# Pairing the embedding transposes and pacing the gathers in a raw-semaphore DLRM bilinear-tower kernel

A Trainium2 kernel in raw Bass, reviewed for correctness before it was run.

## The reference

~~~python
import numpy as np
import jax
import jax.numpy as jnp
def _softmax(x, axis=-1):
    return jax.nn.softmax(x, axis=axis)
def _gelu(x):
    return jax.nn.gelu(x, approximate=True)
def _silu(x):
    return jax.nn.silu(x)
def _sigmoid(x):
    return jax.nn.sigmoid(x)
def _layernorm(x, axis=-1, eps=1e-05):
    m = jnp.mean(x, axis=axis, keepdims=True)
    v = jnp.var(x, axis=axis, keepdims=True)
    return (x - m) / jnp.sqrt(v + eps)
def _scatter_add(tgt, idx, src, axis=0):
    return tgt.at[idx].add(src)
def _segment_sum(src, seg, n):
    return jax.ops.segment_sum(src, seg, n)
kernel_name = 'mk_dlrm_tower_d1_rec_r8_edc466'
def setup_inputs(seed: int=0):
    np.random.seed(seed)
    _w = jnp.asarray
    def _rec_inputs():
        import jax
        import jax.numpy as jnp
        _tk = jax.random.key(seed)
        dense_ctx = jax.random.normal(jax.random.fold_in(_tk, 190), (2048, 16), jnp.float32)
        ids = jnp.stack([jax.random.randint(jax.random.fold_in(_tk, 200 + f), (2048,), 0, v, jnp.int32) for f, v in enumerate([12500, 1000, 12500, 1250, 1250, 12500, 12500, 12500, 1250, 1000, 12500, 12500, 1000, 1250, 125000, 12500, 12500, 1250, 12500, 1250, 1000, 125000, 1000, 12500, 1250, 1000, 12500, 1000, 1250, 12500, 12500, 12500])], axis=1)
        tbl_0 = 0.05 * jax.random.normal(jax.random.fold_in(_tk, 500 + 0), (12500, 64), jnp.float32)
        tbl_1 = 0.05 * jax.random.normal(jax.random.fold_in(_tk, 500 + 1), (1000, 64), jnp.float32)
        tbl_2 = 0.05 * jax.random.normal(jax.random.fold_in(_tk, 500 + 2), (12500, 64), jnp.float32)
        tbl_3 = 0.05 * jax.random.normal(jax.random.fold_in(_tk, 500 + 3), (1250, 64), jnp.float32)
        tbl_4 = 0.05 * jax.random.normal(jax.random.fold_in(_tk, 500 + 4), (1250, 64), jnp.float32)
        tbl_5 = 0.05 * jax.random.normal(jax.random.fold_in(_tk, 500 + 5), (12500, 64), jnp.float32)
        tbl_6 = 0.05 * jax.random.normal(jax.random.fold_in(_tk, 500 + 6), (12500, 64), jnp.float32)
        tbl_7 = 0.05 * jax.random.normal(jax.random.fold_in(_tk, 500 + 7), (12500, 64), jnp.float32)
        tbl_8 = 0.05 * jax.random.normal(jax.random.fold_in(_tk, 500 + 8), (1250, 64), jnp.float32)
        tbl_9 = 0.05 * jax.random.normal(jax.random.fold_in(_tk, 500 + 9), (1000, 64), jnp.float32)
        tbl_10 = 0.05 * jax.random.normal(jax.random.fold_in(_tk, 500 + 10), (12500, 64), jnp.float32)
        tbl_11 = 0.05 * jax.random.normal(jax.random.fold_in(_tk, 500 + 11), (12500, 64), jnp.float32)
        tbl_12 = 0.05 * jax.random.normal(jax.random.fold_in(_tk, 500 + 12), (1000, 64), jnp.float32)
        tbl_13 = 0.05 * jax.random.normal(jax.random.fold_in(_tk, 500 + 13), (1250, 64), jnp.float32)
        tbl_14 = 0.05 * jax.random.normal(jax.random.fold_in(_tk, 500 + 14), (125000, 64), jnp.float32)
        tbl_15 = 0.05 * jax.random.normal(jax.random.fold_in(_tk, 500 + 15), (12500, 64), jnp.float32)
        tbl_16 = 0.05 * jax.random.normal(jax.random.fold_in(_tk, 500 + 16), (12500, 64), jnp.float32)
        tbl_17 = 0.05 * jax.random.normal(jax.random.fold_in(_tk, 500 + 17), (1250, 64), jnp.float32)
        tbl_18 = 0.05 * jax.random.normal(jax.random.fold_in(_tk, 500 + 18), (12500, 64), jnp.float32)
        tbl_19 = 0.05 * jax.random.normal(jax.random.fold_in(_tk, 500 + 19), (1250, 64), jnp.float32)
        tbl_20 = 0.05 * jax.random.normal(jax.random.fold_in(_tk, 500 + 20), (1000, 64), jnp.float32)
        tbl_21 = 0.05 * jax.random.normal(jax.random.fold_in(_tk, 500 + 21), (125000, 64), jnp.float32)
        tbl_22 = 0.05 * jax.random.normal(jax.random.fold_in(_tk, 500 + 22), (1000, 64), jnp.float32)
        tbl_23 = 0.05 * jax.random.normal(jax.random.fold_in(_tk, 500 + 23), (12500, 64), jnp.float32)
        tbl_24 = 0.05 * jax.random.normal(jax.random.fold_in(_tk, 500 + 24), (1250, 64), jnp.float32)
        tbl_25 = 0.05 * jax.random.normal(jax.random.fold_in(_tk, 500 + 25), (1000, 64), jnp.float32)
        tbl_26 = 0.05 * jax.random.normal(jax.random.fold_in(_tk, 500 + 26), (12500, 64), jnp.float32)
        tbl_27 = 0.05 * jax.random.normal(jax.random.fold_in(_tk, 500 + 27), (1000, 64), jnp.float32)
        tbl_28 = 0.05 * jax.random.normal(jax.random.fold_in(_tk, 500 + 28), (1250, 64), jnp.float32)
        tbl_29 = 0.05 * jax.random.normal(jax.random.fold_in(_tk, 500 + 29), (12500, 64), jnp.float32)
        tbl_30 = 0.05 * jax.random.normal(jax.random.fold_in(_tk, 500 + 30), (12500, 64), jnp.float32)
        tbl_31 = 0.05 * jax.random.normal(jax.random.fold_in(_tk, 500 + 31), (12500, 64), jnp.float32)
        _rk = jax.random.fold_in(_tk, 7)
        W_top1 = 0.0606339 * jax.random.normal(jax.random.fold_in(_tk, 801), (272, 512), jnp.float32)
        W_top2 = 0.0441942 * jax.random.normal(jax.random.fold_in(_tk, 802), (512, 256), jnp.float32)
        W_top3 = 0.0625 * jax.random.normal(jax.random.fold_in(_tk, 803), (256, 1), jnp.float32)
        b_top1 = jnp.zeros((512,), jnp.float32)
        b_top2 = jnp.zeros((256,), jnp.float32)
        return (dense_ctx, ids, tbl_0, tbl_1, tbl_2, tbl_3, tbl_4, tbl_5, tbl_6, tbl_7, tbl_8, tbl_9, tbl_10, tbl_11, tbl_12, tbl_13, tbl_14, tbl_15, tbl_16, tbl_17, tbl_18, tbl_19, tbl_20, tbl_21, tbl_22, tbl_23, tbl_24, tbl_25, tbl_26, tbl_27, tbl_28, tbl_29, tbl_30, tbl_31, W_top1, b_top1, W_top2, b_top2, W_top3)
    dense_ctx, ids, tbl_0, tbl_1, tbl_2, tbl_3, tbl_4, tbl_5, tbl_6, tbl_7, tbl_8, tbl_9, tbl_10, tbl_11, tbl_12, tbl_13, tbl_14, tbl_15, tbl_16, tbl_17, tbl_18, tbl_19, tbl_20, tbl_21, tbl_22, tbl_23, tbl_24, tbl_25, tbl_26, tbl_27, tbl_28, tbl_29, tbl_30, tbl_31, W_top1, b_top1, W_top2, b_top2, W_top3 = _rec_inputs()
    def _L0_rec_setup():
        import jax, jax.numpy as jnp
        import numpy as np
        EMB_DIM = 64
        NUM_FIELDS = 32
        NUM_PAIRS = NUM_FIELDS * (NUM_FIELDS - 1) // 2
        D1 = 256
        BATCH = 256
        key = jax.random.key(seed)
        k1, k2, k3 = jax.random.split(key, 3)
        feat_emb = jax.random.normal(k1, (BATCH, NUM_FIELDS, EMB_DIM), dtype=jnp.float32)
        lim_k = float(np.sqrt(6.0 / (EMB_DIM + EMB_DIM)))
        kernel = jax.random.uniform(k2, (EMB_DIM, NUM_PAIRS, EMB_DIM), minval=-lim_k, maxval=lim_k, dtype=jnp.float32)
        lim_w = float(np.sqrt(6.0 / (NUM_PAIRS + D1)))
        W = jax.random.uniform(k3, (D1, NUM_PAIRS), minval=-lim_w, maxval=lim_w, dtype=jnp.float32)
        b = jnp.zeros((D1,), dtype=jnp.float32)
        return {'feat_emb': feat_emb, 'kernel': kernel, 'W': W, 'b': b}
    _L0_rec_all = _L0_rec_setup()
    _L0_rec_in = {k: v for k, v in _L0_rec_all.items() if k in ('kernel', 'W', 'b')}
    del _L0_rec_all
    return {'dense_ctx': dense_ctx, 'ids': ids, 'tbl_0': tbl_0, 'tbl_1': tbl_1, 'tbl_2': tbl_2, 'tbl_3': tbl_3, 'tbl_4': tbl_4, 'tbl_5': tbl_5, 'tbl_6': tbl_6, 'tbl_7': tbl_7, 'tbl_8': tbl_8, 'tbl_9': tbl_9, 'tbl_10': tbl_10, 'tbl_11': tbl_11, 'tbl_12': tbl_12, 'tbl_13': tbl_13, 'tbl_14': tbl_14, 'tbl_15': tbl_15, 'tbl_16': tbl_16, 'tbl_17': tbl_17, 'tbl_18': tbl_18, 'tbl_19': tbl_19, 'tbl_20': tbl_20, 'tbl_21': tbl_21, 'tbl_22': tbl_22, 'tbl_23': tbl_23, 'tbl_24': tbl_24, 'tbl_25': tbl_25, 'tbl_26': tbl_26, 'tbl_27': tbl_27, 'tbl_28': tbl_28, 'tbl_29': tbl_29, 'tbl_30': tbl_30, 'tbl_31': tbl_31, 'W_top1': W_top1, 'b_top1': b_top1, 'W_top2': W_top2, 'b_top2': b_top2, 'W_top3': W_top3, 'L0_rec_kernel': _L0_rec_in['kernel'], 'L0_rec_W': _L0_rec_in['W'], 'L0_rec_b': _L0_rec_in['b']}
def reference(dense_ctx, ids, tbl_0, tbl_1, tbl_2, tbl_3, tbl_4, tbl_5, tbl_6, tbl_7, tbl_8, tbl_9, tbl_10, tbl_11, tbl_12, tbl_13, tbl_14, tbl_15, tbl_16, tbl_17, tbl_18, tbl_19, tbl_20, tbl_21, tbl_22, tbl_23, tbl_24, tbl_25, tbl_26, tbl_27, tbl_28, tbl_29, tbl_30, tbl_31, W_top1, b_top1, W_top2, b_top2, W_top3, L0_rec_kernel, L0_rec_W, L0_rec_b):
    import jax
    import jax.numpy as jnp
    def _L0_rec_ref(feat_emb, kernel, W, b):
        import jax, jax.numpy as jnp
        import numpy as np
        EMB_DIM = 64
        NUM_FIELDS = 32
        NUM_PAIRS = NUM_FIELDS * (NUM_FIELDS - 1) // 2
        D1 = 256
        BATCH = 256
        num_fields = feat_emb.shape[1]
        rows, cols = np.triu_indices(num_fields, k=1)
        p = feat_emb[:, rows, :]
        q = feat_emb[:, cols, :]
        pij = jnp.einsum('bpe,dpe,bpd->bp', p, kernel, q)
        return pij @ W.T + b
    e = jnp.stack([tbl_0[ids[:, 0]], tbl_1[ids[:, 1]], tbl_2[ids[:, 2]], tbl_3[ids[:, 3]], tbl_4[ids[:, 4]], tbl_5[ids[:, 5]], tbl_6[ids[:, 6]], tbl_7[ids[:, 7]], tbl_8[ids[:, 8]], tbl_9[ids[:, 9]], tbl_10[ids[:, 10]], tbl_11[ids[:, 11]], tbl_12[ids[:, 12]], tbl_13[ids[:, 13]], tbl_14[ids[:, 14]], tbl_15[ids[:, 15]], tbl_16[ids[:, 16]], tbl_17[ids[:, 17]], tbl_18[ids[:, 18]], tbl_19[ids[:, 19]], tbl_20[ids[:, 20]], tbl_21[ids[:, 21]], tbl_22[ids[:, 22]], tbl_23[ids[:, 23]], tbl_24[ids[:, 24]], tbl_25[ids[:, 25]], tbl_26[ids[:, 26]], tbl_27[ids[:, 27]], tbl_28[ids[:, 28]], tbl_29[ids[:, 29]], tbl_30[ids[:, 30]], tbl_31[ids[:, 31]]], axis=1)
    z = _L0_rec_ref(e, L0_rec_kernel, L0_rec_W, L0_rec_b)
    z = z.reshape(z.shape[0], -1)
    h = jnp.concatenate([z, dense_ctx], axis=1)
    h = jnp.maximum(h @ W_top1 + b_top1, 0.0)
    h = jnp.maximum(h @ W_top2 + b_top2, 0.0)
    y = h @ W_top3
    return y
_drawn_inputs = setup_inputs
def setup_inputs(seed=0):
    import zlib
    import numpy as np
    out = dict(_drawn_inputs(seed))
    spreads = {'b_top1': (0.0, 0.1), 'b_top2': (0.0, 0.1), 'L0_rec_b': (0.0, 0.1)}
    factors = {'tbl_0': 3.315,
     'tbl_1': 3.028,
     'tbl_2': 3.277,
     'tbl_3': 3.129,
     'tbl_4': 3.495,
     'tbl_5': 3.306,
     'tbl_6': 3.106,
     'tbl_7': 3.179,
     'tbl_8': 3.274,
     'tbl_9': 2.909,
     'tbl_10': 3.265,
     'tbl_11': 3.041,
     'tbl_12': 3.141,
     'tbl_13': 3.235,
     'tbl_14': 3.106,
     'tbl_15': 3.204,
     'tbl_16': 3.382,
     'tbl_17': 3.158,
     'tbl_18': 3.296,
     'tbl_19': 2.921,
     'tbl_20': 3.072,
     'tbl_21': 3.363,
     'tbl_22': 3.569,
     'tbl_23': 2.911,
     'tbl_24': 3.365,
     'tbl_25': 2.944,
     'tbl_26': 3.168,
     'tbl_27': 3.373,
     'tbl_28': 3.32,
     'tbl_29': 3.346,
     'tbl_30': 3.191,
     'tbl_31': 3.218}
    for name, (base, spread) in spreads.items():
        noise = np.random.default_rng([zlib.crc32(name.encode()), seed]).standard_normal(out[name].shape)
        drawn = base * np.exp(spread * noise) if base else spread * noise
        out[name] = jnp.asarray(drawn.astype(out[name].dtype))
    for name, factor in factors.items():
        out[name] = (out[name] * factor).astype(out[name].dtype)
    return out
~~~

## The kernel before

This version passed the check below.

~~~python
from contextlib import ExitStack
import concourse.bass as bass
from concourse import mybir
NUM_FIELDS = 32
EMB = 64
BATCH = 2048
DENSE = 16
D1 = 256
H1 = 512
H2 = 256
P = 128
COLS = 512
DOUBLES = NUM_FIELDS // 2
CHUNK_TILES = (4, 4, 4, 4)
CHUNKS = [(sum(CHUNK_TILES[:i]), tiles) for i, tiles in enumerate(CHUNK_TILES)]
NCHUNKS = len(CHUNKS)
assert sum(CHUNK_TILES) * P == BATCH
LOOKED_UP = 2
LOOKED_FIELDS = (8, 9, 12, 13)
TABLE_ROWS = (1250, 1000, 1000, 1250)
FIELDS = LOOKED_FIELDS + tuple(f for f in range(NUM_FIELDS) if f not in LOOKED_FIELDS)
TABLE_STEPS = 10
TABLE_PARTS = tuple(rows // TABLE_STEPS for rows in TABLE_ROWS)
ONE_HOT_RING = 6
BATCH_DOUBLES = range(2, 6)
BATCHED_FIELDS = 2 * len(BATCH_DOUBLES)
BATCHED_ROWS_OF = range(6, 14)
BATCHED = BATCHED_FIELDS * 2 * len(BATCHED_ROWS_OF)
OTHER_DOUBLES = [j for j in range(DOUBLES) if j not in BATCH_DOUBLES]
OPERANDS = []
for _m in range(1, DOUBLES):
    OPERANDS += [(_m, _j) for _j in range(_m)]
    if _m % 4 == 3:
        OPERANDS.append((_m, None))
NOPERANDS = len(OPERANDS)
FIRST_OPERAND = {m: OPERANDS.index((m, 0)) for m in range(1, DOUBLES)}
SLOTS = [(m, j) for m, j in OPERANDS if m not in BATCHED_ROWS_OF or j is None or j not in BATCH_DOUBLES]
NSLOTS = len(SLOTS)
SLOT_BLOCK = []
BLOCKS = []
for _m, _j in SLOTS:
    SLOT_BLOCK.append(len(BLOCKS))
    BLOCKS += [(_m, _j, 0), (_m, _j, 1)]
NBLOCKS = len(BLOCKS)
NQUADS = NBLOCKS // 4
assert NBLOCKS % 4 == 0 and 2 * NBLOCKS + BATCHED == 496
GROUP_QUADS = 32
HALVES = 2
QUARTER = 32
NGROUPS = -(-NQUADS // GROUP_QUADS)
RING = 3
SUM_LAG = 4
PROD_BLOCKS = 12
PROD_QUADS = PROD_BLOCKS // 4
BATCH_PRODS = 3
TURNED_BEFORE = 2
FIRST_LAYER = 10
LAYER_EVERY = 4
REDUCE_LAG = 2
TURNS_EARLY = {80: 0, 82: 1, 84: 2, 86: 3, 88: 4, 90: 5}
TURNS = {1: 6, 4: 7, 8: 8, 12: 9, 16: 10, 20: 11, 24: 12, 28: 13, 32: 14, 36: 15}
FIRST_BATCH_FROM, FIRST_BATCH_EVERY = 17, 2.3
BATCH_FROM, BATCH_EVERY = 4, 2.4
BATCHED_AT = NQUADS - (NGROUPS - 1) * GROUP_QUADS
BATCHED_ROWS = BATCHED // (HALVES * 4)
SPARE_AT = BATCHED_AT + BATCHED_ROWS
SPARE = 32 - SPARE_AT
assert HALVES * 4 * SPARE == DENSE and BATCHED_ROWS % BATCHED_FIELDS == 0
NSUMS = NGROUPS * HALVES
LAYER_TERMS = [NSUMS] * 4 + [4] * 2 + [2]
NOUTS = len(LAYER_TERMS)
H1_OUTS, H2_OUTS = 4, 6
K_PIECES = [(1, 3), (4, 5), (6, 7), (8, 9), (10, 11), (12, 13), (14, 14), (15, 15)]
def piece_range(piece):
    first, last = K_PIECES[piece]
    start = FIRST_OPERAND[first]
    end = FIRST_OPERAND[last + 1] if last + 1 < DOUBLES else NOPERANDS
    return start, end
def piece_of_row(m):
    return next(n for n, (first, last) in enumerate(K_PIECES) if first <= m <= last)
def last_slot_of_double(j):
    return max(s for s, (m, p) in enumerate(SLOTS) if j in (m, p) or (p is None and m - 3 <= j <= m))
LAST_SLOT = [last_slot_of_double(j) for j in range(DOUBLES)]
def pair_index(a, b):
    r, c = sorted((FIELDS[a], FIELDS[b]))
    return r * NUM_FIELDS - r * (r + 1) // 2 + c - r - 1
def within_doubles(m, half):
    return m - 3 + 2 * half, m - 2 + 2 * half
def block_pairs(n):
    m, j, half = BLOCKS[n]
    if j is None:
        low, high = within_doubles(m, half)
        return (2 * low, 2 * low + 1), (2 * high, 2 * high + 1)
    return (2 * j, 2 * m + half), (2 * j + 1, 2 * m + half)
def batched_row(m, c):
    half, n = divmod(((m - BATCHED_ROWS_OF[0]) * 2 + c) * BATCHED_FIELDS, 4 * BATCHED_ROWS)
    return half, n // BATCHED_ROWS * 32 + BATCHED_AT + n % BATCHED_ROWS
def sum_rows():
    rows = [0] * (NSUMS * P)
    for n in range(NBLOCKS):
        quad = n // 4
        for half, pair in enumerate(block_pairs(n)):
            rows[(quad // GROUP_QUADS * HALVES + half) * P + n % 4 * 32 + quad % GROUP_QUADS] = pair_index(*pair)
    for m in BATCHED_ROWS_OF:
        for c in range(2):
            half, row = batched_row(m, c)
            for r in range(BATCHED_FIELDS):
                rows[(NSUMS - HALVES + half) * P + row + r] = pair_index(2 * BATCH_DOUBLES[0] + r, 2 * m + c)
    return rows
def units(i):
    tiles = CHUNKS[i][1]
    batches = [(m, t) for m in BATCHED_ROWS_OF for t in range(tiles)]
    start, every = (FIRST_BATCH_FROM, FIRST_BATCH_EVERY) if i == 0 else (BATCH_FROM, BATCH_EVERY)
    after = [start + n * every for n in range(len(batches))]
    order, done = [], 0
    for s in range(NSLOTS):
        order.append(("slot", i, s))
        while done < len(batches) and after[done] <= s:
            order.append(("batch", i, batches[done]))
            done += 1
    assert done == len(batches)
    return order
def row_of(unit):
    kind, i, which = unit
    return SLOTS[which][0] if kind == "slot" else which[0]
UNITS = [units(i) for i in range(NCHUNKS)]
ALL_UNITS = [unit for order in UNITS for unit in order]
FIRST_OF_ROW = [{m: next(u for u in order if row_of(u) == m) for m in range(1, DOUBLES)} for order in UNITS]
def last_slot_of_quad(quad):
    return max(s for s in range(NSLOTS) if SLOT_BLOCK[s] <= 4 * quad + 3)
def program():
    steps = [("turn", 0, j) for j in range(LOOKED_UP)] + [("fold", 0, 0)]
    turned = LOOKED_UP
    sums, reduces = [], []
    for at, (kind, i, which) in enumerate(ALL_UNITS):
        if i == 0:
            needed = max(row_of(unit) for unit in ALL_UNITS[at:at + TURNED_BEFORE] if unit[1] == 0)
            steps += [("turn", 0, j) for j in range(turned, needed + 1)]
            turned = max(turned, needed + 1)
        steps.append((kind, i, which))
        if kind == "slot":
            quads = [q for q in range(NQUADS) if last_slot_of_quad(q) == which]
            sums += [(at + SUM_LAG, ("sum", i, q)) for q in quads]
            if which == NSLOTS - 1:
                sums.append((at + SUM_LAG + 1, ("join", i, 0)))
            if i > 0 and which in TURNS:
                steps.append(("turn", i, TURNS[which]))
            if i + 1 < NCHUNKS and which in TURNS_EARLY:
                steps.append(("turn", i + 1, TURNS_EARLY[which]))
            k = (which - FIRST_LAYER) // LAYER_EVERY
            if i > 0 and (which - FIRST_LAYER) % LAYER_EVERY == 0 and 0 <= k < NOUTS:
                steps.append(("layer", i - 1, k))
        else:
            reduces += [(at + REDUCE_LAG * (half + 1), ("reduce", i, (*which, half))) for half in range(HALVES)]
        while reduces and reduces[0][0] <= at:
            steps.append(reduces.pop(0)[1])
        while sums and sums[0][0] <= at:
            steps.append(sums.pop(0)[1])
    steps += [step for at, step in reduces] + [step for at, step in sums]
    steps += [("layer", NCHUNKS - 1, k) for k in range(NOUTS)]
    return steps
PROGRAM = program()
RING_USES = [step for step in PROGRAM if step[0] in ("slot", "batch", "turn", "layer")]
RING_USE = {step: n for n, step in enumerate(RING_USES)}
TURN_USE = {step[1:]: n for n, step in enumerate(step for step in PROGRAM if step[0] == "turn")}
BATCH_USE = {step[1:]: n for n, step in enumerate(step for step in PROGRAM if step[0] == "batch")}
REDUCE_USE = {step[1:]: n for n, step in enumerate(step for step in PROGRAM if step[0] == "reduce")}
BATCHES_TO = [sum(1 for i, b in BATCH_USE if i < chunk) for chunk in range(NCHUNKS + 1)]
def ring_bank(kind, i, which):
    return 2 * (RING_USE[kind, i, which] % RING)
def wait(engine, semaphore, count):
    if count > 0:
        engine.wait_ge(semaphore, count)
def build(nc, tables, ids, looked_ids, dense_t, k_slots, w_cols, l0_b, w_top1, b_top1, w_top2, b_top2, w_top3, out):
    fp32 = mybir.dt.float32
    i32 = mybir.dt.int32
    u32 = mybir.dt.uint32
    ALU = mybir.AluOpType
    ACT = mybir.ActivationFunctionType
    with ExitStack() as ctx:
        def sb(name, shape, dt=fp32):
            return ctx.enter_context(nc.sbuf_tensor(name, shape, dt))
        def psum(name, shape):
            return ctx.enter_context(nc.psum_tensor(name, shape, fp32))
        def sem(name):
            return ctx.enter_context(nc.semaphore(name))
        k_sb = sb("k_sb", [P, NOPERANDS, P])
        emb_first = sb("emb_first", [P, 2, 4, BATCHED_FIELDS, EMB])
        emb = sb("emb", [P, len(OTHER_DOUBLES), 4, 2, EMB])
        emb_t = sb("emb_t", [P, DOUBLES, COLS])
        prod = sb("prod", [P, PROD_BLOCKS, COLS])
        batch_prod = sb("batch_prod", [P, BATCH_PRODS, 2, COLS])
        batch_sums = sb("batch_sums", [P, 4, HALVES, P])
        ids_sb = sb("ids_sb", [P, BATCH // P, NUM_FIELDS], i32)
        ident = sb("ident", [P, P])
        row_sel = sb("row_sel", [P, 63])
        rows_i32 = sb("rows_i32", [P, TABLE_STEPS], i32)
        rows_sb = sb("rows_sb", [P, TABLE_STEPS])
        w_comb_sb = sb("w_comb_sb", [P, NSUMS, H1])
        b_comb_sb = sb("b_comb_sb", [P, H1 // P])
        w2_sb = sb("w2_sb", [P, H1 // P, H2])
        w3_sb = sb("w3_sb", [P, H2 // P])
        l0_b_sb = sb("l0_b_sb", [P, D1 // P])
        b1_sb = sb("b1_sb", [P, H1 // P])
        b2_sb = sb("b2_sb", [P, H2 // P])
        sums_sb = sb("sums_sb", [P, NSUMS, COLS])
        h1_sb = sb("h1_sb", [P, H1 // P, COLS])
        h2_sb = sums_sb[:, 0:H2 // P, :]
        y_sb = h1_sb[0:1, 0, :]
        w_cols_sb, w1_sb = h1_sb[:, 0:D1 // P, :], h1_sb[:, D1 // P:, :]
        tables_sb = batch_prod.rearrange("p a b c -> p (a b c)")[:, 0:2 * LOOKED_UP * TABLE_STEPS * EMB].rearrange(
            "p (f k e) -> p f k e", f=2 * LOOKED_UP, k=TABLE_STEPS)
        looked_ids_sb = sums_sb[:, 0:2 * LOOKED_UP, :].bitcast(i32)
        one_hot = prod
        bilinear = psum("bilinear", [P, 2 * RING, COLS])
        sums = psum("sums", [P, HALVES, COLS])
        s_ids = [sem(f"s_ids{n}") for n in range(2)]
        s_k = [sem(f"s_k{n}") for n in range(len(K_PIECES))]
        s_factors = sem("s_factors")
        s_weights = sem("s_weights")
        s_consts = sem("s_consts")
        s_ident = sem("s_ident")
        s_table = [sem(f"s_table{f}") for f in range(2 * LOOKED_UP)]
        s_looked_ids = sem("s_looked_ids")
        s_rows = sem("s_rows")
        s_rows_float = sem("s_rows_float")
        s_one_hot = sem("s_one_hot")
        s_looked_up = sem("s_looked_up")
        s_folded = sem("s_folded")
        s_folded_out = sem("s_folded_out")
        s_gathered_first = [[sem(f"s_gathered_first{n}_{j}") for j in BATCH_DOUBLES] for n in range(2)]
        s_gathered = [sem(f"s_gathered{j}") for j in OTHER_DOUBLES]
        s_turned = sem("s_turned")
        s_emb_t = sem("s_emb_t")
        s_bilinear = sem("s_bilinear")
        s_prod = sem("s_prod")
        s_batch = sem("s_batch")
        s_batch_prod = sem("s_batch_prod")
        s_reduced = sem("s_reduced")
        s_joined = sem("s_joined")
        s_summed = sem("s_summed")
        s_sums_out = sem("s_sums_out")
        s_dense = sem("s_dense")
        s_layer = sem("s_layer")
        s_layer_out = sem("s_layer_out")
        s_stored = sem("s_stored")
        def cols(i):
            return CHUNKS[i][1] * P
        def gathered(i, j):
            if j in BATCH_DOUBLES:
                return (s_gathered_first[i % 2][BATCH_DOUBLES.index(j)],
                        sum(32 * tiles for _, tiles in CHUNKS[i % 2:i + 1:2]))
            first = CHUNKS[1][0] if j < LOOKED_UP else 0
            return s_gathered[OTHER_DOUBLES.index(j)], 32 * (CHUNKS[i][0] + CHUNKS[i][1] - first)
        def turned(i, j):
            if i == 0 and j < LOOKED_UP:
                return s_looked_up, (j + 1) * TABLE_STEPS
            return s_turned, TURN_USE[i, j] - LOOKED_UP + 1
        def fields_of(i, j, t):
            if j in BATCH_DOUBLES:
                at = 2 * BATCH_DOUBLES.index(j)
                return emb_first[:, i % 2, t, at:at + 2, :]
            return emb[:, OTHER_DOUBLES.index(j), t, :, :]
        block = ctx.enter_context(nc.Block())
        @block.sync
        def _(sp):
            ids_by_tile = ids.rearrange("(t p) f -> p t f", p=P)
            first = CHUNK_TILES[0]
            sp.dma_start(ids_sb[:, 0:first, :], ids_by_tile[:, 0:first, :]).then_inc(s_ids[0], 16)
            sp.dma_start(looked_ids_sb, looked_ids.partition_broadcast(P)).then_inc(s_looked_ids, 16)
            for piece in range(len(K_PIECES)):
                start, end = piece_range(piece)
                sp.dma_start(k_sb[:, start:end, :], k_slots[:, start:end, :]).then_inc(s_k[piece], 16)
                if piece == 0:
                    sp.dma_start(ids_sb[:, first:, :], ids_by_tile[:, first:, :]).then_inc(s_ids[1], 16)
            for i in range(NCHUNKS):
                at = CHUNKS[i][0] * P
                sp.wait_ge(s_sums_out, (i + 1) * NSUMS)
                for b in range(8):
                    row = 32 * (b % 4) + SPARE_AT
                    sp.dma_start(sums_sb[row:row + SPARE, NSUMS - HALVES + b // 4, 0:cols(i)],
                                 dense_t[b * SPARE:(b + 1) * SPARE, at:at + cols(i)]).then_inc(s_dense, 16)
                sp.wait_ge(s_layer_out, (i + 1) * NOUTS)
                sp.dma_start(out[:, at:at + cols(i)], y_sb[:, 0:cols(i)]).then_inc(s_stored, 16)
            sp.wait_ge(s_stored, NCHUNKS * 16)
        @block.gpsimd
        def _(pool):
            nc.gpsimd.iota(rows_i32[:], pattern=[[1, TABLE_STEPS]], base=0,
                           channel_multiplier=TABLE_STEPS).then_inc(s_rows, 1)
            pool.wait_ge(s_ids[0], 16)
            for i, (start, tiles) in enumerate(CHUNKS):
                if i == 1:
                    pool.wait_ge(s_consts, 1)
                    pool.wait_ge(s_ids[1], 16)
                for j in range(LOOKED_UP if i == 0 else 0, DOUBLES):
                    if j not in BATCH_DOUBLES:
                        if i > (1 if j < LOOKED_UP else 0):
                            pool.wait_ge(*turned(i - 1, j))
                    elif i > 1:
                        pool.wait_ge(*turned(i - 2, j))
                        pool.wait_ge(s_batch_prod, BATCHES_TO[i - 1])
                    for f in (2 * j, 2 * j + 1):
                        for t in range(tiles):
                            nc.gpsimd.indirect_dma_start(
                                fields_of(i, j, t)[:, f % 2, :], None, tables[f],
                                bass.IndirectOffsetOnAxis(ap=ids_sb[:, start + t, f:f + 1].bitcast(u32), axis=0),
                            ).then_inc(gathered(i, j)[0], 16)
                    if i == 0 and j == LOOKED_UP:
                        pool.wait_ge(s_consts, 1)
                        nc.gpsimd.affine_select(out=ident[:], in_=ident[:], compare_op=ALU.not_equal, fill=1.0,
                                                base=0, pattern=[[-1, P]], channel_multiplier=1).then_inc(s_ident, 1)
        @block.scalar
        def _(act):
            for f in range(2 * LOOKED_UP):
                act.dma_start(tables_sb[0:TABLE_PARTS[f], f, :, :],
                              tables[f].rearrange("(p k) e -> p k e", k=TABLE_STEPS)).then_inc(s_table[f], 16)
            factors = (
                (w_cols_sb, w_cols.rearrange("(k p) n -> p k n", p=P)),
                (w1_sb, w_top1[0:D1, :].rearrange("(k p) n -> p k n", p=P)),
                (l0_b_sb[:], l0_b),
                (b1_sb[:], b_top1),
            )
            for dst, src in factors:
                act.dma_start(dst, src).then_inc(s_factors, 16)
            weights = [
                (w2_sb[:], w_top2.rearrange("(g p) n -> p g n", p=P)),
                (w3_sb[:], w_top3),
                (b2_sb[:], b_top2),
            ]
            for b in range(8):
                row = 32 * (b % 4) + SPARE_AT
                weights.append((w_comb_sb[row:row + SPARE, NSUMS - HALVES + b // 4, :],
                                w_top1[D1 + b * SPARE:D1 + (b + 1) * SPARE, :]))
            for dst, src in weights:
                act.dma_start(dst, src).then_inc(s_weights, 16)
            def turn_out(i, j):
                act.wait_ge(*turned(i, j))
                if i > 0:
                    act.wait_ge(s_prod, (i - 1) * NSLOTS + LAST_SLOT[j] + 1)
                    if j in BATCHED_ROWS_OF:
                        act.wait_ge(s_batch_prod, BATCH_USE[i - 1, (j, CHUNKS[i - 1][1] - 1)] + 1)
                nc.scalar.activation(emb_t[:, j, 0:cols(i)], bilinear[:, ring_bank("turn", i, j), 0:cols(i)],
                                     ACT.Copy).then_inc(s_emb_t, 1)
            def group_out(i, g):
                if g < NGROUPS - 1:
                    act.wait_ge(s_summed, i * NQUADS + GROUP_QUADS * (g + 1))
                else:
                    act.wait_ge(s_joined, i + 1)
                wait(act, s_layer, i * NOUTS)
                for half in range(HALVES):
                    nc.scalar.activation(sums_sb[:, g * HALVES + half, 0:cols(i)], sums[:, half, 0:cols(i)],
                                         ACT.Copy).then_inc(s_sums_out, 1)
            def layer_out(i, k):
                n = cols(i)
                source = bilinear[:, ring_bank("layer", i, k), 0:n]
                act.wait_ge(s_layer, i * NOUTS + k + 1)
                if k == 0:
                    wait(act, s_stored, i * 16)
                if k < H1_OUTS:
                    nc.scalar.activation(h1_sb[:, k, 0:n], source, ACT.Relu,
                                         bias=b_comb_sb[:, k:k + 1]).then_inc(s_layer_out, 1)
                elif k < H2_OUTS:
                    m = k - H1_OUTS
                    nc.scalar.activation(h2_sb[:, m, 0:n], source, ACT.Relu,
                                         bias=b2_sb[:, m:m + 1]).then_inc(s_layer_out, 1)
                else:
                    nc.scalar.activation(y_sb[:, 0:n], source[0:1, :], ACT.Copy).then_inc(s_layer_out, 1)
            def reduce(i, m, t, c):
                use = BATCH_USE[i, (m, t)]
                act.wait_ge(s_batch_prod, use + 1)
                if REDUCE_USE[i, (m, t, c)] == 2 * BATCHES_TO[i]:
                    wait(act, s_joined, i)
                half, row = batched_row(m, c)
                for f in range(BATCHED_FIELDS):
                    products = batch_prod[:, use % BATCH_PRODS, c, f * EMB:(f + 1) * EMB]
                    last = nc.scalar.activation(products, products, ACT.Copy,
                                                accum_out=batch_sums[:, t, half, row + f:row + f + 1])
                last.then_inc(s_reduced, 1)
            act.wait_ge(s_consts, 4)
            for kind, i, which in PROGRAM:
                if kind == "turn":
                    turn_out(i, which)
                elif kind == "sum" and (which + 1) % GROUP_QUADS == 0:
                    group_out(i, which // GROUP_QUADS)
                elif kind == "join":
                    group_out(i, NGROUPS - 1)
                elif kind == "reduce":
                    reduce(i, *which)
                elif kind == "layer":
                    layer_out(i, which)
        @block.vector
        def _(dve):
            nc.vector.memset(ident[:], 0.0).then_inc(s_consts, 1)
            nc.vector.memset(row_sel[:], 0.0).then_inc(s_consts, 1)
            dve.wait_ge(s_consts, 2)
            nc.vector.memset(row_sel[:, 31:32], 1.0).then_inc(s_consts, 1)
            nc.vector.memset(batch_sums[:], 0.0).then_inc(s_consts, 1)
            dve.wait_ge(s_rows, 1)
            nc.vector.tensor_copy(rows_sb[:], rows_i32[:]).then_inc(s_rows_float, 1)
            dve.wait_ge(s_rows_float, 1)
            dve.wait_ge(s_looked_ids, 16)
            for j in range(LOOKED_UP):
                for k in range(TABLE_STEPS):
                    n = j * TABLE_STEPS + k
                    wait(dve, s_looked_up, n - ONE_HOT_RING + 1)
                    at = n % ONE_HOT_RING * 2
                    nc.vector.tensor_scalar(one_hot[:, at:at + 2, :], looked_ids_sb[:, 2 * j:2 * j + 2, :],
                                            rows_sb[:, k:k + 1], None, ALU.is_equal).then_inc(s_one_hot, 1)
            dve.wait_ge(s_factors, 16 * 4)
            dve.wait_ge(s_folded, 1)
            nc.vector.tensor_tensor(b_comb_sb[:], bilinear[:, NSUMS, 0:H1 // P], b1_sb[:], ALU.add).then_inc(s_folded_out, 1)
            for at, g in enumerate(reversed(range(NSUMS))):
                dve.wait_ge(s_folded, at + 2)
                if g >= NSUMS - HALVES:
                    parts_out = [slice(32 * b, 32 * b + SPARE_AT) for b in range(4)]
                else:
                    parts_out = [slice(0, P)]
                for rows in parts_out:
                    last = nc.vector.tensor_copy(w_comb_sb[rows, g, :], bilinear[rows, g, :])
                last.then_inc(s_folded_out, 1)
            def multiply(i, s):
                m, j = SLOTS[s]
                n = cols(i)
                g = i * NSLOTS + s
                bank = ring_bank("slot", i, s)
                quad = i * NQUADS + SLOT_BLOCK[s] // 4
                at = (i * NBLOCKS + SLOT_BLOCK[s]) % PROD_BLOCKS
                wait(dve, s_summed, quad - PROD_QUADS + 1)
                dve.wait_ge(s_bilinear, g + 1)
                if j is None:
                    for half, by in enumerate((slice(EMB, P), slice(0, EMB))):
                        for rows, double in zip((slice(0, EMB), slice(EMB, P)), within_doubles(m, half)):
                            last = nc.vector.tensor_tensor(prod[rows, at + half, 0:n], bilinear[rows, bank + half, 0:n],
                                                           emb_t[by, double, 0:n], ALU.mult)
                else:
                    last = nc.vector.tensor_tensor(prod[:, at:at + 2, 0:n], bilinear[:, bank:bank + 2, 0:n],
                                                   emb_t[:, j:j + 1, 0:n].to_broadcast([P, 2, n]), ALU.mult)
                last.then_inc(s_prod, 1)
            def multiply_batch(i, m, t):
                use = BATCH_USE[i, (m, t)]
                bank = ring_bank("batch", i, (m, t))
                wait(dve, s_reduced, 2 * (use - BATCH_PRODS + 1))
                dve.wait_ge(s_batch, use + 1)
                first = emb_first[:, i % 2, t, :, :].rearrange("p f e -> p (f e)").unsqueeze(1)
                nc.vector.tensor_tensor(batch_prod[:, use % BATCH_PRODS, :, :], bilinear[:, bank:bank + 2, :],
                                        first.to_broadcast([P, 2, COLS]), ALU.mult).then_inc(s_batch_prod, 1)
            for kind, i, which in PROGRAM:
                if kind == "slot":
                    multiply(i, which)
                elif kind == "batch":
                    multiply_batch(i, *which)
        @block.tensor
        def _(pe):
            def look_up(j):
                bank = ring_bank("turn", 0, j)
                for k in range(TABLE_STEPS):
                    n = j * TABLE_STEPS + k
                    pe.wait_ge(s_one_hot, n + 1)
                    for c in range(2):
                        f = 2 * j + c
                        if k == 0:
                            pe.wait_ge(s_table[f], 16)
                        parts = TABLE_PARTS[f]
                        for e in range(0, EMB, QUARTER):
                            col = c * EMB + e
                            last = nc.tensor.matmul(bilinear[col:col + QUARTER, bank, :],
                                                    tables_sb[0:parts, f, k, e:e + QUARTER],
                                                    one_hot[0:parts, n % ONE_HOT_RING * 2 + c, :],
                                                    start=k == 0, stop=k == TABLE_STEPS - 1, tile_position=(0, col))
                    last.then_inc(s_looked_up, 1)
            def fold():
                pe.wait_ge(s_factors, 16 * 4)
                pe.wait_ge(s_emb_t, LOOKED_UP)
                for m in range(H1 // P):
                    for k in range(D1 // P):
                        last = nc.tensor.matmul(bilinear[:, NSUMS, m:m + 1], w1_sb[:, k, m * P:(m + 1) * P],
                                                l0_b_sb[:, k:k + 1], start=k == 0, stop=k == D1 // P - 1)
                last.then_inc(s_folded, 1)
                for g in reversed(range(NSUMS)):
                    for k in range(D1 // P):
                        last = nc.tensor.matmul(bilinear[:, g, :], w_cols_sb[:, k, g * P:(g + 1) * P], w1_sb[:, k, :],
                                                start=k == 0, stop=k == D1 // P - 1)
                    last.then_inc(s_folded, 1)
                pe.wait_ge(s_consts, 4)
                pe.wait_ge(s_ident, 1)
                pe.wait_ge(s_folded_out, 1 + NSUMS)
            def ring_free(kind, i, which):
                use = RING_USE[kind, i, which] - RING
                if use < 0:
                    return
                kind, i, which = RING_USES[use]
                if kind == "slot":
                    pe.wait_ge(s_prod, i * NSLOTS + which + 1)
                elif kind == "batch":
                    pe.wait_ge(s_batch_prod, BATCH_USE[i, which] + 1)
                elif kind == "turn":
                    pe.wait_ge(s_emb_t, TURN_USE[i, which] + 1)
                else:
                    pe.wait_ge(s_layer_out, i * NOUTS + which + 1)
            def turn(i, j):
                ring_free("turn", i, j)
                pe.wait_ge(*gathered(i, j))
                for t in range(CHUNKS[i][1]):
                    last = nc.tensor.transpose(bilinear[:, ring_bank("turn", i, j), t * P:(t + 1) * P],
                                               fields_of(i, j, t), ident[:])
                last.then_inc(s_turned, 1)
            def row_ready(unit):
                m, i = row_of(unit), unit[1]
                if FIRST_OF_ROW[i][m] == unit:
                    if i == 0:
                        pe.wait_ge(s_k[piece_of_row(m)], 16)
                    pe.wait_ge(s_emb_t, TURN_USE[i, m] + 1)
            def slot(i, s):
                m, j = SLOTS[s]
                n = cols(i)
                bank = ring_bank("slot", i, s)
                operand = OPERANDS.index((m, j))
                row_ready(("slot", i, s))
                ring_free("slot", i, s)
                for row in (0, EMB):
                    for col in range(0, P, QUARTER):
                        double = m if j is not None else within_doubles(m, row // EMB)[col // EMB]
                        last = nc.tensor.matmul(bilinear[col:col + QUARTER, bank + row // EMB, 0:n],
                                                k_sb[row:row + EMB, operand, col:col + QUARTER],
                                                emb_t[row:row + EMB, double, 0:n], start=True, stop=True,
                                                tile_position=(row, col))
                last.then_inc(s_bilinear, 1)
            def batch(i, m, t):
                bank = ring_bank("batch", i, (m, t))
                operand = FIRST_OPERAND[m] + BATCH_DOUBLES[0]
                row_ready(("batch", i, (m, t)))
                ring_free("batch", i, (m, t))
                for row in (0, EMB):
                    for col in range(0, P, QUARTER):
                        last = nc.tensor.matmul(bilinear[col:col + QUARTER, bank + row // EMB, :],
                                                emb_t[row:row + EMB, m, t * P + col:t * P + col + QUARTER],
                                                k_sb[row:row + EMB, operand:operand + len(BATCH_DOUBLES), :],
                                                start=True, stop=True, tile_position=(row, col))
                last.then_inc(s_batch, 1)
            def join(i):
                pe.wait_ge(s_reduced, 2 * BATCHES_TO[i + 1])
                for half in range(HALVES):
                    for t in range(CHUNKS[i][1]):
                        for col in range(0, P, QUARTER):
                            last = nc.tensor.matmul(sums[col:col + QUARTER, half, t * P:(t + 1) * P],
                                                    batch_sums[:, t, half, col:col + QUARTER], ident[:],
                                                    start=False, stop=t == CHUNKS[i][1] - 1, tile_position=(0, col))
                last.then_inc(s_joined, 1)
            def sum_quad(i, quad):
                n = cols(i)
                group, pos = divmod(quad, GROUP_QUADS)
                if pos == 0:
                    wait(pe, s_sums_out, i * NSUMS + group * HALVES)
                pe.wait_ge(s_prod, i * NSLOTS + last_slot_of_quad(quad) + 1)
                at = (i * NBLOCKS + 4 * quad) % PROD_BLOCKS
                for half in range(HALVES):
                    rows = slice(half * EMB, (half + 1) * EMB)
                    for b in range(4):
                        last = nc.tensor.matmul(sums[32 * b:32 * b + 32, half, 0:n], row_sel[rows, 31 - pos:63 - pos],
                                                prod[rows, at + b, 0:n], start=pos == 0,
                                                stop=pos == GROUP_QUADS - 1,
                                                tile_position=(half * EMB, 32 * b))
                last.then_inc(s_summed, 1)
            def layer(i, k):
                n = cols(i)
                if i == 0 and k == 0:
                    pe.wait_ge(s_weights, 16 * 11)
                ring_free("layer", i, k)
                if k < H1_OUTS:
                    pe.wait_ge(s_sums_out, (i + 1) * NSUMS)
                elif k < H2_OUTS:
                    pe.wait_ge(s_layer_out, i * NOUTS + H1_OUTS)
                else:
                    pe.wait_ge(s_layer_out, i * NOUTS + H2_OUTS)
                for term in range(LAYER_TERMS[k]):
                    if k < H1_OUTS:
                        if term == NSUMS - HALVES:
                            pe.wait_ge(s_dense, (i + 1) * (16 * 8))
                        weights, x = w_comb_sb[:, term, k * P:(k + 1) * P], sums_sb[:, term, 0:n]
                    elif k < H2_OUTS:
                        weights, x = w2_sb[:, term, (k - H1_OUTS) * P:(k - H1_OUTS + 1) * P], h1_sb[:, term, 0:n]
                    else:
                        weights, x = w3_sb[:, term:term + 1], h2_sb[:, term, 0:n]
                    last = nc.tensor.matmul(bilinear[0:weights.shape[1], ring_bank("layer", i, k), 0:n], weights, x,
                                            start=term == 0, stop=term == LAYER_TERMS[k] - 1)
                last.then_inc(s_layer, 1)
            for kind, i, which in PROGRAM:
                if kind == "fold":
                    fold()
                elif kind == "turn" and i == 0 and which < LOOKED_UP:
                    look_up(which)
                elif kind == "turn":
                    turn(i, which)
                elif kind == "slot":
                    slot(i, which)
                elif kind == "batch":
                    batch(i, *which)
                elif kind == "sum":
                    sum_quad(i, which)
                elif kind == "join":
                    join(i)
                elif kind == "layer":
                    layer(i, which)
def kernel(**inputs):
    import numpy as np
    import concourse.bacc as bacc
    from concourse.bass_utils import run_bass_kernel_spmd
    nc = bacc.Bacc("TRN2", target_bir_lowering=False, num_devices=1)
    arrays = {}
    def give(name, a):
        a = np.ascontiguousarray(a)
        arrays[name] = a
        return nc.dram_tensor(name, a.shape, mybir.dt.from_np(a.dtype), kind="ExternalInput").ap()
    def columns(v):
        return np.asarray(v).reshape(-1, P).T
    tables = [give(f"table_{f}", inputs[f"tbl_{f}"]) for f in FIELDS]
    ids = give("ids", np.asarray(inputs["ids"])[:, FIELDS])
    looked_ids = give("looked_ids", np.asarray(inputs["ids"])[0:CHUNK_TILES[0] * P, LOOKED_FIELDS].T)
    dense_t = give("dense_t", np.asarray(inputs["dense_ctx"]).T)
    k = np.asarray(inputs["L0_rec_kernel"])
    def operand_of(a, b):
        pair = k[:, pair_index(a, b), :]
        return pair if FIELDS[a] > FIELDS[b] else pair.T
    operands = np.zeros((2, EMB, NOPERANDS, 2, EMB), k.dtype)
    for s, (m, j) in enumerate(OPERANDS):
        if j is None:
            for half in range(2):
                for r, double in enumerate(within_doubles(m, half)):
                    operands[half, :, s, r] = operand_of(2 * double + half, 2 * double + 1 - half)
        else:
            for half in range(2):
                for r in range(2):
                    operands[half, :, s, r] = operand_of(2 * m + half, 2 * j + r)
    k_slots = give("k_slots", operands.reshape(P, NOPERANDS, P))
    w_cols = give("w_cols", np.asarray(inputs["L0_rec_W"])[:, sum_rows()])
    l0_b = give("l0_b", columns(inputs["L0_rec_b"]))
    w_top1 = give("w_top1", inputs["W_top1"])
    b_top1 = give("b_top1", columns(inputs["b_top1"]))
    w_top2 = give("w_top2", inputs["W_top2"])
    b_top2 = give("b_top2", columns(inputs["b_top2"]))
    w_top3 = give("w_top3", columns(inputs["W_top3"]))
    out = nc.dram_tensor("out", (1, BATCH), mybir.dt.float32, kind="ExternalOutput").ap()
    build(nc, tables, ids, looked_ids, dense_t, k_slots, w_cols, l0_b, w_top1, b_top1, w_top2, b_top2, w_top3, out)
    r = run_bass_kernel_spmd(nc, [arrays], core_ids=[0])
    return np.asarray(r.results[0]["out"]).reshape(BATCH, 1)
~~~

## The change

For chunks after the first, the change transposes two field doubles into the two PSUM banks of one ring slot and evacuates them with a single ScalarE copy. This halves the number of turn steps, their ring uses and their activations, and the turns are laid out again over the slots of each chunk. The gathers on the Pool queue are also paced: chunk 0 keeps a lead of three doubles over the transposes, and later chunks start each double's gather when the bilinear work has reached a set count. Turns are now keyed by `(j, several)`, and `TURN_OF` maps each double to the turn that covers it.

~~~diff
--- before.py
+++ after.py
@@ -56,12 +56,14 @@
 TURNED_BEFORE = 2
 FIRST_LAYER = 10
 LAYER_EVERY = 4
 REDUCE_LAG = 2
-TURNS_EARLY = {80: 0, 82: 1, 84: 2, 86: 3, 88: 4, 90: 5}
-TURNS = {1: 6, 4: 7, 8: 8, 12: 9, 16: 10, 20: 11, 24: 12, 28: 13, 32: 14, 36: 15}
+TURNS_EARLY = {84: 0, 87: 2, 90: 4}
+TURNS = {8: 6, 17: 8, 27: 10, 40: 12, 54: 14}
 FIRST_BATCH_FROM, FIRST_BATCH_EVERY = 17, 2.3
 BATCH_FROM, BATCH_EVERY = 4, 2.4
+GATHER_LEAD, LEAD_FROM = 3, 7
+GATHER_FROM, GATHER_EVERY = 40, 4.6
 BATCHED_AT = NQUADS - (NGROUPS - 1) * GROUP_QUADS
 BATCHED_ROWS = BATCHED // (HALVES * 4)
 SPARE_AT = BATCHED_AT + BATCHED_ROWS
 SPARE = 32 - SPARE_AT
@@ -128,26 +130,26 @@
 FIRST_OF_ROW = [{m: next(u for u in order if row_of(u) == m) for m in range(1, DOUBLES)} for order in UNITS]
 def last_slot_of_quad(quad):
     return max(s for s in range(NSLOTS) if SLOT_BLOCK[s] <= 4 * quad + 3)
 def program():
-    steps = [("turn", 0, j) for j in range(LOOKED_UP)] + [("fold", 0, 0)]
+    steps = [("turn", 0, (j, 1)) for j in range(LOOKED_UP)] + [("fold", 0, 0)]
     turned = LOOKED_UP
     sums, reduces = [], []
     for at, (kind, i, which) in enumerate(ALL_UNITS):
         if i == 0:
             needed = max(row_of(unit) for unit in ALL_UNITS[at:at + TURNED_BEFORE] if unit[1] == 0)
-            steps += [("turn", 0, j) for j in range(turned, needed + 1)]
+            steps += [("turn", 0, (j, 1)) for j in range(turned, needed + 1)]
             turned = max(turned, needed + 1)
         steps.append((kind, i, which))
         if kind == "slot":
             quads = [q for q in range(NQUADS) if last_slot_of_quad(q) == which]
             sums += [(at + SUM_LAG, ("sum", i, q)) for q in quads]
             if which == NSLOTS - 1:
                 sums.append((at + SUM_LAG + 1, ("join", i, 0)))
             if i > 0 and which in TURNS:
-                steps.append(("turn", i, TURNS[which]))
+                steps.append(("turn", i, (TURNS[which], 2)))
             if i + 1 < NCHUNKS and which in TURNS_EARLY:
-                steps.append(("turn", i + 1, TURNS_EARLY[which]))
+                steps.append(("turn", i + 1, (TURNS_EARLY[which], 2)))
             k = (which - FIRST_LAYER) // LAYER_EVERY
             if i > 0 and (which - FIRST_LAYER) % LAYER_EVERY == 0 and 0 <= k < NOUTS:
                 steps.append(("layer", i - 1, k))
         else:
@@ -162,8 +164,9 @@
 PROGRAM = program()
 RING_USES = [step for step in PROGRAM if step[0] in ("slot", "batch", "turn", "layer")]
 RING_USE = {step: n for n, step in enumerate(RING_USES)}
 TURN_USE = {step[1:]: n for n, step in enumerate(step for step in PROGRAM if step[0] == "turn")}
+TURN_OF = {(i, j + n): use for (i, (j, several)), use in TURN_USE.items() for n in range(several)}
 BATCH_USE = {step[1:]: n for n, step in enumerate(step for step in PROGRAM if step[0] == "batch")}
 REDUCE_USE = {step[1:]: n for n, step in enumerate(step for step in PROGRAM if step[0] == "reduce")}
 BATCHES_TO = [sum(1 for i, b in BATCH_USE if i < chunk) for chunk in range(NCHUNKS + 1)]
 def ring_bank(kind, i, which):
@@ -254,9 +257,9 @@
             return s_gathered[OTHER_DOUBLES.index(j)], 32 * (CHUNKS[i][0] + CHUNKS[i][1] - first)
         def turned(i, j):
             if i == 0 and j < LOOKED_UP:
                 return s_looked_up, (j + 1) * TABLE_STEPS
-            return s_turned, TURN_USE[i, j] - LOOKED_UP + 1
+            return s_turned, TURN_OF[i, j] - LOOKED_UP + 1
         def fields_of(i, j, t):
             if j in BATCH_DOUBLES:
                 at = 2 * BATCH_DOUBLES.index(j)
                 return emb_first[:, i % 2, t, at:at + 2, :]
@@ -292,8 +295,12 @@
                 if i == 1:
                     pool.wait_ge(s_consts, 1)
                     pool.wait_ge(s_ids[1], 16)
                 for j in range(LOOKED_UP if i == 0 else 0, DOUBLES):
+                    if i > 0:
+                        pool.wait_ge(s_bilinear, int(GATHER_FROM + GATHER_EVERY * ((i - 1) * DOUBLES + j)))
+                    elif j >= LEAD_FROM:
+                        pool.wait_ge(*turned(0, j - GATHER_LEAD))
                     if j not in BATCH_DOUBLES:
                         if i > (1 if j < LOOKED_UP else 0):
                             pool.wait_ge(*turned(i - 1, j))
                     elif i > 1:
@@ -332,15 +339,18 @@
                 weights.append((w_comb_sb[row:row + SPARE, NSUMS - HALVES + b // 4, :],
                                 w_top1[D1 + b * SPARE:D1 + (b + 1) * SPARE, :]))
             for dst, src in weights:
                 act.dma_start(dst, src).then_inc(s_weights, 16)
-            def turn_out(i, j):
+            def turn_out(i, j, several):
                 act.wait_ge(*turned(i, j))
                 if i > 0:
-                    act.wait_ge(s_prod, (i - 1) * NSLOTS + LAST_SLOT[j] + 1)
-                    if j in BATCHED_ROWS_OF:
-                        act.wait_ge(s_batch_prod, BATCH_USE[i - 1, (j, CHUNKS[i - 1][1] - 1)] + 1)
-                nc.scalar.activation(emb_t[:, j, 0:cols(i)], bilinear[:, ring_bank("turn", i, j), 0:cols(i)],
+                    doubles = range(j, j + several)
+                    act.wait_ge(s_prod, (i - 1) * NSLOTS + max(LAST_SLOT[d] for d in doubles) + 1)
+                    batched = [d for d in doubles if d in BATCHED_ROWS_OF]
+                    if batched:
+                        act.wait_ge(s_batch_prod, BATCH_USE[i - 1, (batched[-1], CHUNKS[i - 1][1] - 1)] + 1)
+                bank, n = ring_bank("turn", i, (j, several)), cols(i)
+                nc.scalar.activation(emb_t[:, j:j + several, 0:n], bilinear[:, bank:bank + several, 0:n],
                                      ACT.Copy).then_inc(s_emb_t, 1)
             def group_out(i, g):
                 if g < NGROUPS - 1:
                     act.wait_ge(s_summed, i * NQUADS + GROUP_QUADS * (g + 1))
@@ -378,9 +388,9 @@
                 last.then_inc(s_reduced, 1)
             act.wait_ge(s_consts, 4)
             for kind, i, which in PROGRAM:
                 if kind == "turn":
-                    turn_out(i, which)
+                    turn_out(i, *which)
                 elif kind == "sum" and (which + 1) % GROUP_QUADS == 0:
                     group_out(i, which // GROUP_QUADS)
                 elif kind == "join":
                     group_out(i, NGROUPS - 1)
@@ -451,9 +461,9 @@
                     multiply_batch(i, *which)
         @block.tensor
         def _(pe):
             def look_up(j):
-                bank = ring_bank("turn", 0, j)
+                bank = ring_bank("turn", 0, (j, 1))
                 for k in range(TABLE_STEPS):
                     n = j * TABLE_STEPS + k
                     pe.wait_ge(s_one_hot, n + 1)
                     for c in range(2):
@@ -496,21 +506,23 @@
                 elif kind == "turn":
                     pe.wait_ge(s_emb_t, TURN_USE[i, which] + 1)
                 else:
                     pe.wait_ge(s_layer_out, i * NOUTS + which + 1)
-            def turn(i, j):
-                ring_free("turn", i, j)
-                pe.wait_ge(*gathered(i, j))
-                for t in range(CHUNKS[i][1]):
-                    last = nc.tensor.transpose(bilinear[:, ring_bank("turn", i, j), t * P:(t + 1) * P],
-                                               fields_of(i, j, t), ident[:])
+            def turn(i, j, several):
+                ring_free("turn", i, (j, several))
+                bank = ring_bank("turn", i, (j, several))
+                for n in range(several):
+                    pe.wait_ge(*gathered(i, j + n))
+                    for t in range(CHUNKS[i][1]):
+                        last = nc.tensor.transpose(bilinear[:, bank + n, t * P:(t + 1) * P], fields_of(i, j + n, t),
+                                                   ident[:])
                 last.then_inc(s_turned, 1)
             def row_ready(unit):
                 m, i = row_of(unit), unit[1]
                 if FIRST_OF_ROW[i][m] == unit:
                     if i == 0:
                         pe.wait_ge(s_k[piece_of_row(m)], 16)
-                    pe.wait_ge(s_emb_t, TURN_USE[i, m] + 1)
+                    pe.wait_ge(s_emb_t, TURN_OF[i, m] + 1)
             def slot(i, s):
                 m, j = SLOTS[s]
                 n = cols(i)
                 bank = ring_bank("slot", i, s)
@@ -586,12 +598,12 @@
                 last.then_inc(s_layer, 1)
             for kind, i, which in PROGRAM:
                 if kind == "fold":
                     fold()
-                elif kind == "turn" and i == 0 and which < LOOKED_UP:
-                    look_up(which)
+                elif kind == "turn" and i == 0 and which[0] < LOOKED_UP:
+                    look_up(which[0])
                 elif kind == "turn":
-                    turn(i, which)
+                    turn(i, *which)
                 elif kind == "slot":
                     slot(i, which)
                 elif kind == "batch":
                     batch(i, *which)
~~~

## The check

The check is the build for the chip, then a run in the instruction-level simulator with its race detector on. The run must end, and the outputs must be finite and agree with the reference within bounds. The ways it can end:

A. it passes
B. a data race: two accesses to the same memory (SBUF, PSUM or DRAM) that nothing orders, a PSUM bank conflict among them
C. a semaphore race: a wait that different increments can meet, or an increment or clear that is not ordered with a wait and can change what the wait sees
D. deadlock or hang: instructions wait on each other for ever, whether the build finds the cycle, the simulator stops, or the run times out
E. NaN or inf turns up in an output or on the way
F. wrong values: finite, but they differ from the reference by more than the check allows
G. a read of memory that was never written or still holds another tile's data, or an access out of bounds
H. the build refuses the kernel: no space, an operand or instruction that the hardware rules do not allow, or a check of the builder such as low-precision accumulation
I. the chip stops the program with an error

## The review, before the run

Constants first. `NOPERANDS` is 124 and `NSLOTS` is 92. `NQUADS` is 46 and `NSUMS` is 4, and there are 32 batches per chunk. Rows 1 to 5 fill slots 0–15, so row 6 starts at slot 16 and row 15 at slot 76.

**Turn schedule against first use (least trusted).** PE, ACT and DVE each walk `PROGRAM` in order, so a turn must precede on PE every unit that waits for it. The new table is `TURNS = {8: 6, 17: 8, 27: 10, 40: 12, 54: 14}`.
- By slots alone this looks fine: row 6 at slot 16, row 8 at 22, row 10 at 31, row 12 at 45, row 14 at 62.
- Batches also use rows 6–13. For `i > 0` they start at `BATCH_FROM, BATCH_EVERY = 4, 2.4`, which is unchanged.
- `after[0]` is 4, so `after[done] <= s` places batch `(6, 0)` directly after slot 4. Batch `(6, 1)` follows slot 7.
- The turn for doubles 6 and 7 is appended only at slot 8. The old table had `1: 6`, ahead of that batch.

The numbers for chunk 1:
- `FIRST_OF_ROW[1][6]` is that batch, so `row_ready` emits `pe.wait_ge(s_emb_t, TURN_OF[i, m] + 1)`.
- Chunk 0 uses turns 0–15, and the early pairs of chunk 1 are turns 16, 17 and 18. `(1, (6, 2))` is therefore turn 19, and PE waits for `s_emb_t >= 20`.
- Only 19 increments can arrive. The twentieth comes from `turn_out(1, 6, 2)`, which needs `s_turned >= 18` from transposes that PE issues after this wait.
- PE therefore waits on work behind itself in its own queue.

The other engines then stop too.
- DVE waits in `multiply_batch` for `s_batch >= 33`.
- ACT reaches the reduce of that batch before the turn and waits for `s_batch_prod >= 33`.
- Pool stops at gather `(1, 13)`, needing `s_bilinear >= 99` when the count is 97.
- SP waits for chunk 0's `s_layer_out`, whose layers come at slot 10 and later.

No other producer raises `s_emb_t`.

The remaining batches are placed safely: `(8, 0)` follows slot 24 against its turn at 17, `(10, 0)` slot 43 against 27, and `(12, 0)` slot 62 against 40.

**Gather pacing.** The `s_bilinear` thresholds run 40–109, 113–182 and 187–256. The matching turns sit at counts 85–147, 177–239 and 269–331, so each gather can be released before its turn. In chunk 0, `turned(0, j - GATHER_LEAD)` asks only for doubles already gathered. `s_ident` is raised at j = 2, before any lead wait. No cycle arises here.

**`emb` and `emb_first` reuse.** The old waits on `turned(i - 1, j)`, `turned(i - 2, j)` and `s_batch_prod` remain, and the new waits only add order. `TURN_OF` points both doubles of a pair at one turn, and `s_turned` rises after the second double's last transpose.

**`emb_t` overwrite.** ACT waits for the larger `LAST_SLOT` of the pair. For the early pairs that is slot 77, 79 or 81, against turns at 84, 87 and 90. `batched[-1]` is the later batch row, which covers both. Safe.

**PSUM ring.** Three slots of two banks plus two `sums` banks make eight. A paired turn uses `bank` and `bank + 1`. `ring_free` waits for the use three earlier, and PE has already waited for the use six earlier, so a stale second bank is excluded. Each transpose stays inside one bank. The ACT copy spans two banks, as the DVE multiplies already do. No bank conflict is visible.

**Keys and build.** `ring_bank`, `TURN_USE`, `look_up(which[0])` and `turn_out(i, *which)` all use the tuple form. Nothing raises `KeyError`, and the operand shapes are legal.

**Semaphore kinds.** `s_bilinear`, `s_turned` and `s_emb_t` each have one producer engine and rise by one in order, so no wait can be met by a wrong increment.

**Numerics.** The arithmetic is unchanged, and no new uninitialised read appears.

Chances: A 2, B 2, C 1, D 92, E 0.5, F 1, G 0.5, H 0.5, I 0.5.

Forecast: D

## The result

The version deadlocked.

~~~text
DeadlockException: Deadlock detected!
simulate(): machine quiescent with 6 timeline(s) still parked — deadlock:
  core 0 I-2359: parked on SemWait { wait: SyncWait { sync_type: semaphore, id: 150, ant_name: Some("s_batch_prod"), wait_mode: sem_ge_imm, wait_value: Some(33), wait_reg: None }, receive_overhead_ns: 4 }
  core 0 I-4701: parked on SemWait { wait: SyncWait { sync_type: semaphore, id: 149, ant_name: Some("s_batch"), wait_mode: sem_ge_imm, wait_value: Some(33), wait_reg: None }, receive_overhead_ns: 7 }
  core 0 I-4703: parked on DeviceAcquire { device: Engine { engine: DVE, component: WAIT_STAGE }, role: OTHER, parts: DeviceParts { mask: 65535, mode: 0 } }
  core 0 I-73: parked on SemWait { wait: SyncWait { sync_type: semaphore, id: 157, ant_name: Some("s_layer_out"), wait_mode: sem_ge_imm, wait_value: Some(7), wait_reg: None }, receive_overhead_ns: 0 }
  core 0 I-7722: parked on SemWait { wait: SyncWait { sync_type: semaphore, id: 146, ant_name: Some("s_emb_t"), wait_mode: sem_ge_imm, wait_value: Some(20), wait_reg: None }, receive_overhead_ns: 12 }
  core 0 I-796: parked on SemWait { wait: SyncWait { sync_type: semaphore, id: 147, ant_name: Some("s_bilinear"), wait_mode: sem_ge_imm, wait_value: Some(99), wait_reg: None }, receive_overhead_ns: 8 }
  Core 0: PE waits for ACT, ACT waits for DVE, DVE waits for PE.
  Core 0: PE is stuck at I-7722 (EventSemaphore, just before kernel.py:547): s_emb_t (Sem146) is 19 and must be >= 20. ACT I-2380 (Activation, kernel.py:352) would add 1, but comes 18 instructions after I-2359, where ACT is stuck; 20 more instructions would add to it.
  Core 0: ACT is stuck at I-2359 (EventSemaphore, just before kernel.py:386): s_batch_prod (Sem150) is 32 and must be >= 33. DVE I-4701 (TensorTensor, kernel.py:455) would add 1, but DVE is stuck at it; 95 more instructions would add to it.
  Core 0: DVE is stuck at I-4701 (TensorTensor, kernel.py:455): s_batch (Sem149) is 32 and must be >= 33. PE I-7730 (Matmult, kernel.py:547) would add 1, but comes 8 instructions after I-7722, where PE is stuck; 95 more instructions would add to it.
  Core 0: PL is stuck at I-796 (EventSemaphore, just before kernel.py:311): s_bilinear (Sem147) is 97 and must be >= 99. PE I-7749 (Matmult, kernel.py:535) would add 1, but comes 25 instructions after I-7722, where PE is stuck; 270 more instructions would add to it.
[cut]
~~~

## The repair

A later version passed the same check. Against the failing version:

~~~diff
--- before.py
+++ after.py
@@ -60,7 +60,7 @@
 TURNS_EARLY = {84: 0, 87: 2, 90: 4}
 TURNS = {8: 6, 17: 8, 27: 10, 40: 12, 54: 14}
 FIRST_BATCH_FROM, FIRST_BATCH_EVERY = 17, 2.3
-BATCH_FROM, BATCH_EVERY = 4, 2.4
+BATCH_FROM, BATCH_EVERY = 11, 2.3
 GATHER_LEAD, LEAD_FROM = 3, 7
 GATHER_FROM, GATHER_EVERY = 40, 4.6
 BATCHED_AT = NQUADS - (NGROUPS - 1) * GROUP_QUADS
~~~

## Why

**The fault.** Of two schedules that must agree, one was changed without the other. The change moved the turn of doubles 6 and 7 to slot 8, in `TURNS = {8: 6, 17: 8, 27: 10, 40: 12, 54: 14}`. It left `BATCH_FROM, BATCH_EVERY = 4, 2.4` as it was. The old table had `1: 6`, so double 6 was turned before the first batch.

**Code order on PE in chunk 1.**
1. `units` puts batch `(6, 0)` after slot 4 and `(6, 1)` after slot 7, because `after` is 4, 6.4, 8.8 and so on.
2. `program` appends `("turn", 1, (6, 2))` after slot 8.

The waiter therefore comes first. Batch `(6, 0)` is `FIRST_OF_ROW[1][6]`, so `row_ready` emits `pe.wait_ge(s_emb_t, TURN_OF[i, m] + 1)`. Chunk 0 has turns 0–15 and the early pairs are 16–18, so this turn is number 19 and the wait is for 20. The holder is the turn's ACT copy, which needs `s_turned >= 18`. That increment comes from transposes which PE issues only after the wait.

**The message.** It agrees with this count. PE stands at `s_emb_t (Sem146) is 19 and must be >= 20`, just before the matmul line of `batch`.

The cycle the tool prints closes earlier, through DVE:
- On ACT, the first reduce of batch `(6, 0)` is placed `REDUCE_LAG` units after it, behind slot 6 and so ahead of the turn copy. ACT stops there at `s_batch_prod` 32 against 33.
- DVE stops in `multiply_batch` at `s_batch` 32 against 33. PE would raise it with a matmul that comes 8 instructions after its wait.

The second reduce of that batch also precedes the turn copy, behind batch `(6, 1)`. Even without both reduces, ACT would have stopped at the turn's own `s_turned` wait. The reduces only decide which cycle is reported.

Pool and SP are victims. Pool waits for 99, which is `int(40 + 4.6 * 13)`, the gather of double 13 in chunk 1. The count is 92 slots of chunk 0 plus slots 0–4, or 97. SP waits for `s_layer_out` to reach 7, and those layers start at slot 10.

**The repair.** `BATCH_FROM, BATCH_EVERY = 11, 2.3` is its only line. Batch `(6, 0)` now follows slot 11, three slots after the turn, on PE, ACT and DVE alike, since all three walk one `PROGRAM`. The later pairs hold too: `(8, 0)` follows slot 30 against 17, `(10, 0)` slot 48 against 27, and `(12, 0)` slot 67 against 40. The last batch follows slot 83, so `assert done == len(batches)` still holds. The order itself is corrected, so this is a cure and not a silenced check.

The new start does the work. By the order alone, 8 would suffice, since the turn is appended with slot 8 before the batch unit that follows; this was not run. The step from 2.4 to 2.3 is not needed for the order: from 11 at 2.4 the last batch would follow slot 86. That too was not run.

The paired copies, `TURN_OF` and the gather pacing were left as they were and passed, so they are not the cause. Chunks 2 and 3 use the same tables and would have met the same order, but the run never reached them.

## On a chip

Yes, it would hang on a chip: the wait on PE can only be met through work later in PE's own stream, and the Trainium skill's page "Debugging Trainium Hangs" names unsatisfiable semaphore waits as a usual cause of kernel hangs, which end in an execution timeout. This rests on the code's order and on that page; no run on a chip is shown.

## The review in hindsight

The review was right in both cause and letter. The deciding step was to refuse the slot comparison as enough: "By slots alone this looks fine", followed by "Batches also use rows 6–13". It then placed batch `(6, 0)` after slot 4 from the unchanged `BATCH_FROM, BATCH_EVERY` and set that against the turn at slot 8.

Numbering the turns gave `s_emb_t >= 20` with only 19 available, which is what the tool printed. The side figures also match: 33 for `s_batch` and `s_batch_prod`, and 99 against 97 for Pool. It also saw that ACT reaches the reduce before the turn, which is why the reported cycle runs through DVE.

The places it closed as safe (the paired ring banks, `emb_t` reuse and the gather pacing) were all kept unchanged in the version that passed. No real flaw shows.

## What to carry to other kernels

When a hand-written schedule table is moved, list every kind of work that consumes what it produces and recompute the first consumer of each kind; here the slots of row 6 start at 16, but its batches started after slot 4. Where several engines walk one static program, a wait whose only producer comes later in the waiter's own stream, or depends on work later in it, can never be met, so number the producing step and compare the wait value with what has been issued before it. In a deadlock report, separate the engines in the cycle from those merely starved by it: pacing waits, such as Pool's here, can show up as parked without being at fault.
